# A change to a kernel

A Trainium2 kernel in Tile for eight cores. Each change is traced through the code before it is run; then its result is given, and at the end why.

## The inputs

From the reference program:

~~~python
kernel_name = 'mk_adaln_d1_jaxref_r4_572efa'
~~~

The reference program's inputs, by name, type and shape, before any split over the cores:

~~~text
L0_attn_x: bfloat16 [2, 2048, 256]
L0_attn_Wq: bfloat16 [256, 256]
L0_attn_bq: bfloat16 [256]
L0_attn_Wk: bfloat16 [256, 256]
L0_attn_bk: bfloat16 [256]
L0_attn_Wv: bfloat16 [256, 256]
L0_attn_bv: bfloat16 [256]
L0_attn_Wo: bfloat16 [256, 256]
L0_attn_bo: bfloat16 [256]
L0_ffn_w1: bfloat16 [8, 256, 128]
L0_ffn_b1: bfloat16 [8, 128]
L0_ffn_w2: bfloat16 [8, 128, 256]
L0_ffn_b2: bfloat16 [8, 256]
L0_ffn_centroids: bfloat16 [8, 256]
L0_ffn_w_route: bfloat16 [8, 256]
L0_c: bfloat16 [2, 256]
L0_wmod: bfloat16 [256, 1536]
~~~

## The kernel

This version passes the check below.

~~~python
from concourse import mybir, bass
from concourse.mybir import AxisListType, EngineType
from concourse.replica_groups import get_cc_xor_peer_info
F32 = mybir.dt.float32
BF = mybir.dt.bfloat16
A = mybir.AluOpType
ACT = mybir.ActivationFunctionType
def input_shard_spec():
    return {
        "L0_attn_x": ("core_a", ("core_b", "hbm"), None),
        "L0_c": ("core_a", None),
    }
def kernel(tc, ins, outs):
    nc = tc.nc
    V, S, P, T, SP = nc.vector, nc.scalar, nc.gpsimd, nc.tensor, nc.sync
    out = outs[0]
    groups = [list(range(8))]
    order = {EngineType.PE, EngineType.DVE, EngineType.Activation, EngineType.SP, EngineType.Pool}
    with (
        tc.sbuf_pool(name="k", bufs=1) as k,
        tc.sbuf_pool(name="w", bufs=2) as w,
        tc.psum_pool(name="ps", bufs=1) as ps,
    ):
        y = k.tile([128, 4, 256], BF, name="y")
        every = [k.tile([128, 8, 256], BF, name=f"every{t}") for t in range(4)]
        with tc.manual_schedule(engines=order):
            x = k.tile([128, 4, 256], BF, name="x")
            xv = ins["L0_attn_x"][0, :, :].rearrange("(p t) e -> p t e", t=4)
            rowc = k.tile([2, 128], BF, name="rowc")
            rows = k.tile([12, 128], BF, name="rows")
            wm = k.tile([128, 2, 1536], BF, name="wm")
            wmv = ins["L0_wmod"][:, :].rearrange("(k p) n -> p k n", p=128)
            wk = k.tile([128, 2, 256], BF, name="wk")
            wv = k.tile([128, 2, 256], BF, name="wv")
            wq = k.tile([128, 2, 256], BF, name="wq")
            wo = k.tile([128, 2, 256], BF, name="wo")
            brow = k.tile([128, 512], BF, name="brow")
            w1 = k.tile([128, 8, 2, 128], BF, name="w1")
            w2 = k.tile([128, 8, 256], BF, name="w2")
            b2 = k.tile([128, 256], BF, name="b2")
            cen = k.tile([8, 256], BF, name="cen")
            wr = k.tile([8, 256], BF, name="wr")
            def wnat(n):
                return ins[n][:, :].rearrange("(c p) i -> p c i", p=128)
            def halves(n):
                return ins[n][:].rearrange("(k p) -> k p", p=128)
            dma = SP.dma_start
            dum = k.tile([128, 512], BF, name="dum")
            V.memset(dum[:], 0.0)
            ones = k.tile([128, 128], BF, name="ones")
            pid = nc.vector.partition_id()
            r0 = nc.vector.snap((pid // 4) * 4)
            V.memset(ones[:], 1.0)
            V.memset(brow[:], 0.0)
            V.memset(b2[:], 0.0)
            gpad = k.tile([128, 4, 128], BF, name="gpad")
            V.memset(gpad[:], 0.0)
            sel = k.tile([128, 128], BF, name="sel")
            V.memset(sel[:], 0.0)
            V.memset(sel[0:1, :], 1.0)
            dma(out=x[:, 0:2, :], in_=xv[:, 0:2, :])
            dma(out=rowc[:], in_=ins["L0_c"][:, :].rearrange("b (k p) -> (b k) p", p=128))
            dma(out=x[:, 2:4, :], in_=xv[:, 2:4, :])
            dma(out=wk[:], in_=wnat("L0_attn_Wk"))
            dma(out=wv[:], in_=wnat("L0_attn_Wv"))
            dma(out=wm[:, :, 0:512], in_=wmv[:, :, 0:512])
            dma(out=brow[0:1, 0:256], in_=ins["L0_attn_bk"][:].unsqueeze(0))
            dma(out=brow[0:1, 256:512], in_=ins["L0_attn_bv"][:].unsqueeze(0))
            dma(out=wq[:], in_=wnat("L0_attn_Wq"))
            dma(out=rows[0:2, :], in_=halves("L0_attn_bq"))
            dma(out=rows[2:4, :], in_=halves("L0_attn_bo"))
            dma(out=rows[4:12, :], in_=ins["L0_ffn_b1"][:, :])
            dma(out=wm[:, :, 512:1536], in_=wmv[:, :, 512:1536])
            dma(out=wo[:], in_=wnat("L0_attn_Wo"))
            dma(out=cen[:], in_=ins["L0_ffn_centroids"][:, :])
            dma(out=wr[:], in_=ins["L0_ffn_w_route"][:, :])
            dma(out=w2[:], in_=ins["L0_ffn_w2"][:, :, :].rearrange("e h d -> h e d"))
            dma(out=b2[0:8, :], in_=ins["L0_ffn_b2"][:, :])
            dma(out=w1[:], in_=ins["L0_ffn_w1"][:, :, :].rearrange("e (p k) h -> p e k h", k=2))
            warm = k.tile([128, 1], F32, name="warm")
            S.activation(warm[:], ones[:, 0:1], ACT.Exp)
            ident = k.tile([128, 128], BF, name="ident")
            P.memset(ident[:], 0.0)
            P.affine_select(out=ident[:], in_=ident[:], compare_op=A.not_equal, fill=1.0, base=0,
                            pattern=[[-1, 128]], channel_multiplier=1)
            mhalf = k.tile([128, 4], F32, name="mhalf")
            P.memset(mhalf[:], -0.5)
            mask = k.tile([128, 8, 16], F32, name="mask")
            P.memset(mask[:], 1.0)
            P.affine_select(out=mask[:], in_=mask[:], compare_op=A.is_ge, fill=0.0, base=0,
                            pattern=[[-16, 8], [0, 16]], channel_multiplier=1)
            P.affine_select(out=mask[:], in_=mask[:], compare_op=A.is_ge, fill=0.0, base=15,
                            pattern=[[16, 8], [0, 16]], channel_multiplier=-1)
            kvp = ps.tile([128, 512], F32, tag="m", bufs=2, name="kvp")
            idle = [kvp, True]
            def dummies(n, cols=256):
                for _ in range(n):
                    c = 512 if idle[1] else cols
                    T.matmul(idle[0][:, 0:c], dum[:, 0:128], dum[:, 0:c], start=idle[1], stop=False, skip_group_check=True)
                    idle[1] = False
            dummies(4, 512)
            def ln_stats(src, nt, nm, before_aggr=None, between=None, before_eps=None):
                st = w.tile([128, nt, 6], F32, name="st" + nm)
                mv = w.tile([128, nt, 2], F32, name="mv" + nm)
                for i in range(nt):
                    if i == 1 and between:
                        between()
                    V.bn_stats(st[:, i, :], src[:, i, :])
                if before_aggr:
                    before_aggr()
                for i in range(nt):
                    V.bn_aggr(mv[:, i, :], st[:, i, :])
                if before_eps:
                    before_eps()
                ve = w.tile([128, nt], F32, name="ve" + nm)
                V.tensor_scalar(ve[:], mv[:, :, 1], 1e-5, None, op0=A.add)
                rs = w.tile([128, nt], F32, name="rs" + nm)
                P.tensor_tensor(rs[:], ve[:], mhalf[:, 0:nt], op=A.pow)
                return mv, rs
            def norm(dst, src, mv, rs, i):
                V.tensor_scalar(dst[:, i, :], src[:, i, :], mv[:, i, 0:1], rs[:, i:i + 1], op0=A.subtract, op1=A.mult)
            hT = k.tile([128, 2, 512], BF, name="hT")
            aff1 = k.tile([128, 4], F32, name="aff1")
            ln, xns, kvs_, ems = {}, {}, {}, {}
            def norm1(t):
                xns[t] = k.tile([128, 1, 256], BF, name=f"xn{t}")
                mv, rs = ln[t // 2]
                V.tensor_scalar(xns[t][:, 0, :], x[:, t, :], mv[:, t % 2, 0:1], rs[:, t % 2:t % 2 + 1], op0=A.subtract, op1=A.mult)
            xps = {}
            def flip(t):
                xps[t] = ps.tile([128, 2, 128], BF, tag="tp", bufs=2, name="xp")
                for kk in range(2):
                    T.transpose(xps[t][:, kk, :], xns[t][:, 0, kk * 128:kk * 128 + 128], ident[:])
            def modulate(t):
                sl = slice(t * 128, t * 128 + 128)
                for kk in range(2):
                    if t % 2:
                        S.activation(hT[:, kk, sl], xps[t][:, kk, :], ACT.Identity, bias=aff1[:, kk:kk + 1], scale=aff1[:, 2 + kk:3 + kk])
                    else:
                        V.tensor_scalar(hT[:, kk, sl], xps[t][:, kk, :], aff1[:, 2 + kk:3 + kk], aff1[:, kk:kk + 1], op0=A.mult, op1=A.add)
            def mod_mm(chunks, nm, step=1):
                n = len(chunks) * 2
                mp = ps.tile([128, n, 2], F32, tag="m", bufs=2, name="mp" + nm)
                for j in range(n):
                    base = chunks[j // 2] * 256
                    cols = slice(base + (j % 2) * 128, base + (j % 2) * 128 + 128) if step == 1 else slice(base + j % 2, base + 256, 2)
                    for kk in range(2):
                        T.matmul(mp[:, j, :], wm[:, kk, cols], shl[:, kk, :], start=(kk == 0), stop=(kk == 1))
                return mp
            cTp = ps.tile([128, 2], BF, tag="m", bufs=2, name="cTp")
            T.transpose(cTp[:], rowc[:], ident[0:2, 0:2])
            cT = k.tile([128, 2], F32, name="cT")
            th = k.tile([128, 2], F32, name="th")
            ln[0] = ln_stats(x[:, 0:2, :], 2, "a0", lambda: V.tensor_copy(cT[:], cTp[:]))
            S.activation(th[:], cT[:], ACT.Tanh, scale=0.5)
            s2 = k.tile([128, 2], F32, name="s2")
            shl = k.tile([128, 2, 2], BF, name="shl")
            V.scalar_tensor_tensor(s2[:], th[:], 1.0, cT[:], op0=A.add, op1=A.mult)
            def mid_a():
                V.tensor_copy(shl[:, :, 0], s2[:])
            def mid_b():
                V.tensor_tensor(shl[:, :, 1], s2[:], shl[:, :, 0], op=A.subtract)
            ln[1] = ln_stats(x[:, 2:4, :], 2, "a1", mid_b, mid_a, lambda: norm1(0))
            norm1(1)
            wkvT = k.tile([128, 2, 512], BF, name="wkvT")
            dummies(4)
            for i, wt in enumerate((wk, wv)):
                tp = ps.tile([128, 2, 256], BF, tag="AB"[i], bufs=2, name="tpkv")
                for c in range(2):
                    for kk in range(2):
                        T.transpose(tp[:, kk, c * 128:c * 128 + 128], wt[:, c, kk * 128:kk * 128 + 128], ident[:])
                S.copy(wkvT[:, :, i * 256:i * 256 + 256], tp[:])
            dummies(1)
            mpa = mod_mm((0, 1), "a")
            flip(0)
            dummies(1)
            flip(1)
            m_a = k.tile([128, 4], F32, name="m_a")
            V.tensor_reduce(m_a[:], mpa[:], axis=AxisListType.X, op=A.add)
            V.tensor_scalar(aff1[:, 2:4], m_a[:, 2:4], 0.5, 1.0, op0=A.mult, op1=A.add)
            V.tensor_scalar(aff1[:, 0:2], m_a[:, 0:2], 0.5, None, op0=A.mult)
            modulate(0)
            norm1(2)
            norm1(3)
            allst = k.tile([128, 8, 66], BF, name="allst")
            exchange = tc.collective(replica_groups=groups, shared_outs=[allst[:]], sems=1)
            cc = exchange.__enter__()
            Vt = k.tile([128, 4, 256], BF, name="Vt")
            Rt = k.tile([128, 4, 256], BF, name="Rt")
            Et = k.tile([128, 4, 256], BF, name="Et")
            def state(t):
                for src in (Rt, Et):
                    for g in range(2):
                        gs = slice(g * 128, g * 128 + 128)
                        T.matmul(kvp[:, gs], Vt[:, t, gs], src[:, t, gs], start=False, stop=False, skip_group_check=True)
                    for g in range(2):
                        gs = slice(g * 128, g * 128 + 128)
                        T.matmul(kvp[:, 256 + g:257 + g], src[:, t, gs], ones[:, 0:1], start=False, stop=(t == 3 and src is Et), skip_group_check=True)
            def project_bias(b):
                kv = [ps.tile([128, 2, 256], F32, tag=tag, bufs=2, name="kv" + tag) for tag in "AB"]
                for t in (b, b + 2):
                    kvs_[t] = [kv[0][:, t // 2, :], kv[1][:, t // 2, :]]
                for i in range(2):
                    T.matmul(kv[i][:], sel[:], brow[:, i * 256:i * 256 + 256].unsqueeze(1).to_broadcast([128, 2, 256]), start=True, stop=False, skip_group_check=True)
            def project(t):
                for i in range(2):
                    for kk in range(2):
                        T.matmul(kvs_[t][i], hT[:, kk, t * 128:t * 128 + 128], wkvT[:, kk, i * 256:i * 256 + 256], start=False, stop=(kk == 1), skip_group_check=True)
            ems = {}
            def feat_min(t):
                ems[t] = w.tile([128, 256], BF, name="em")
                V.tensor_scalar(ems[t][:], kvs_[t][0], 0.0, None, op0=A.min)
            def feat_max(t):
                V.tensor_scalar(Rt[:, t, :], kvs_[t][0], 0.0, None, op0=A.max)
            def feat_act(t):
                S.copy(Vt[:, t, :], kvs_[t][1])
                S.activation(Et[:, t, :], ems[t][:], ACT.Exp)
            t1 = k.tile([128, 2, 512], BF, name="t1")
            QT = k.tile([128, 2, 512], BF, name="QT")
            mone = k.tile([128, 1], F32, name="mone")
            P.memset(mone[:], -1.0)
            wqT = k.tile([128, 2, 256], BF, name="wqT")
            rcol = k.tile([128, 12], F32, name="rcol")
            bq1 = k.tile([128, 2], F32, name="bq1")
            eqs, qps = {}, {}
            tpq_ = []
            def q_weights():
                tpq = ps.tile([128, 2, 256], BF, tag="m", bufs=2, name="tpq")
                tpq_.append(tpq)
                for c in range(2):
                    for kk in range(2):
                        T.transpose(tpq[:, kk, c * 128:c * 128 + 128], wq[:, c, kk * 128:kk * 128 + 128], ident[:])
            def q_bias():
                rowT = ps.tile([128, 12], BF, tag="m", bufs=2, name="rowT")
                T.transpose(rowT[:], rows[:], ident[0:12, 0:12])
                rowT_.append(rowT)
            rowT_ = []
            def q_bias2():
                S.copy(rcol[:], rowT_[0][:])
                P.tensor_scalar(bq1[:], rcol[:, 0:2], 1.0, None, op0=A.add)
            def q_mm(h):
                hs = slice(h * 256, h * 256 + 256)
                for c in range(2):
                    qps[h, c] = ps.tile([128, 256], F32, tag=("tp", "B")[h], bufs=2, name="qp")
                    for kk in range(2):
                        T.matmul(qps[h, c][:], wqT[:, kk, c * 128:c * 128 + 128], hT[:, kk, hs], start=(kk == 0), stop=(kk == 1))
            def q_evac(h, c):
                hs = slice(h * 256, h * 256 + 256)
                if c == 0:
                    S.activation(t1[:, 0, hs], qps[h, 0][:], ACT.Identity, bias=bq1[:, 0:1])
                else:
                    V.tensor_scalar(t1[:, 1, hs], qps[h, 1][:], bq1[:, 1:2], None, op0=A.add)
            def q_exp(h):
                hs = slice(h * 256, h * 256 + 256)
                eqs[h] = w.tile([128, 2, 256], BF, name="eq")
                V.tensor_scalar(eqs[h][:], t1[:, :, hs], 1.0, None, op0=A.min)
                S.activation(eqs[h][:], eqs[h][:], ACT.Exp, bias=mone[:])
            def q_max(h):
                hs = slice(h * 256, h * 256 + 256)
                V.tensor_tensor(QT[:, :, hs], t1[:, :, hs], eqs[h][:], op=A.max)
            woT = k.tile([128, 2, 256], BF, name="woT")
            dga = k.tile([128, 2, 128], BF, name="dga")
            dgb = k.tile([128, 2, 128], BF, name="dgb")
            wos = k.tile([128, 2, 256], BF, name="wos")
            aff2 = k.tile([128, 4], F32, name="aff2")
            m_r = k.tile([128, 4, 2], F32, name="m_r")
            gab = k.tile([128, 2, 2], F32, name="gab")
            sgn = k.tile([128, 2, 2], F32, name="sgn")
            gboc = k.tile([128, 2], F32, name="gboc")
            def mod_gates():
                mp = ps.tile([128, 4, 2], F32, tag="m", bufs=2, name="mpg")
                for j in range(4):
                    base = (2, 5)[j // 2] * 256 + (j % 2) * 128
                    for kk in range(2):
                        T.matmul(mp[:, j, :], wm[:, kk, base:base + 128], shl[:, kk, :], start=(kk == 0), stop=(kk == 1))
                return mp
            def mod_gates2(mp):
                V.tensor_reduce(m_r[:, 0:2].rearrange("p a b -> p (a b)"), mp[:], axis=AxisListType.X, op=A.add)
                g = m_r[:, 0:2, :]
                P.tensor_scalar(sgn[:], g, 0.0, 0.5, op0=A.is_ge, op1=A.subtract)
                P.tensor_tensor(gab[:], sgn[:], g, op=A.mult)
                P.tensor_scalar(gab[:], gab[:], 2.0, 0.5, op0=A.mult, op1=A.max)
                P.tensor_tensor(gab[:], gab[:], sgn[:], op=A.mult)
                P.tensor_tensor(wos[:], wo[:], gab[:, 0, :].unsqueeze(2).to_broadcast([128, 2, 256]), op=A.mult)
            def mod_ffn():
                mp = ps.tile([128, 4, 2], F32, tag="m", bufs=2, name="mpf")
                for j in range(4):
                    base = (3, 4)[j // 2] * 256
                    for kk in range(2):
                        T.matmul(mp[:, j, :], wm[:, kk, base + j % 2:base + 256:2], shl[:, kk, :], start=(kk == 0), stop=(kk == 1))
                return mp
            def mod_ffn2(mp):
                V.tensor_reduce(m_r[:, 2:4].rearrange("p a b -> p (a b)"), mp[:], axis=AxisListType.X, op=A.add)
            def aff2_cols():
                P.tensor_scalar(aff2[:, 0:2], m_r[:, 2, :], 0.5, None, op0=A.mult)
                P.tensor_scalar(aff2[:, 2:4], m_r[:, 3, :], 0.5, 1.0, op0=A.mult, op1=A.add)
            def diag(dst, cols):
                P.tensor_tensor(dst[:], ident[:].unsqueeze(1).to_broadcast([128, 2, 128]), cols.unsqueeze(2).to_broadcast([128, 2, 128]), op=A.mult)
            tpo_ = []
            def wo_T_mm():
                tpo = ps.tile([128, 2, 256], BF, tag="B", bufs=2, name="tpo")
                tpo_.append(tpo)
                for c in range(2):
                    for kk in range(2):
                        T.transpose(tpo[:, kk, c * 128:c * 128 + 128], wos[:, c, kk * 128:kk * 128 + 128], ident[:])
            gb = k.tile([128, 256], F32, name="gb")
            def gb_rows():
                gbp = ps.tile([128, 256], F32, tag="B", bufs=2, name="gbp")
                for c in range(2):
                    T.matmul(gbp[:, c * 128:c * 128 + 128], ones[:], dgb[:, c, :], start=True, stop=True)
                S.copy(gb[:], gbp[:])
            w2g = k.tile([128, 8, 256], BF, name="w2g")
            b2g = k.tile([128, 256], BF, name="b2g")
            def w2_gate(lo, hi):
                for e in range(lo, hi):
                    P.tensor_tensor(w2g[:, e, :], w2[:, e, :], gb[:], op=A.mult)
            csq = k.tile([8, 256], F32, name="csq")
            css = k.tile([8, 1], F32, name="css")
            crn = k.tile([8, 1], F32, name="crn")
            cn = k.tile([8, 256], BF, name="cn")
            rT = k.tile([128, 2, 16], BF, name="rT")
            def router1():
                S.activation(csq[:], cen[:], ACT.Square, accum_out=css[:])
                P.tensor_scalar(css[:], css[:], 1e-24, None, op0=A.max)
                P.tensor_tensor(crn[:], css[:], mhalf[0:8, 0:1], op=A.pow)
            def router2():
                tpr = ps.tile([128, 2, 16], BF, tag="tp", bufs=2, name="tpr")
                for kk in range(2):
                    T.transpose(tpr[:, kk, 0:8], wr[:, kk:256:2], ident[0:8, 0:8])
                    T.transpose(tpr[:, kk, 8:16], cn[:, kk:256:2], ident[0:8, 0:8])
                S.copy(rT[:], tpr[:])
            project_bias(0)
            dummies(1)
            modulate(1)
            project(0)
            q_bias()
            feat_min(0)
            feat_max(0)
            feat_act(0)
            q_bias2()
            flip(2)
            project_bias(1)
            flip(3)
            project(1)
            modulate(2)
            modulate(3)
            feat_min(1)
            feat_max(1)
            feat_act(1)
            project(2)
            mpg = mod_gates()
            mod_gates2(mpg)
            state(0)
            project(3)
            feat_min(2)
            feat_max(2)
            feat_act(2)
            state(1)
            q_weights()
            P.tensor_tensor(gboc[:], rcol[:, 2:4], gab[:, 0, :], op=A.mult)
            feat_min(3)
            feat_max(3)
            feat_act(3)
            S.copy(wqT[:], tpq_[0][:])
            state(2)
            state(3)
            q_mm(0)
            q_mm(1)
            diag(dga, gboc[:])
            st = k.tile([128, 66], BF, name="kvst")
            for q in range(4):
                qs = slice(q * 32, q * 32 + 32)
                o = st[qs, 0:64].rearrange("p (g d) -> p g d", g=2)
                i_ = kvp[qs, 0:256].rearrange("p (g d) -> p g d", g=2)[:, :, q * 32:q * 32 + 32]
                V.tensor_copy(o, i_)
            V.tensor_copy(st[:, 64:66], kvp[:, 256:258])
            (recv,) = cc.sems
            inc = cc.remote_dma_broadcast_einops(allst[:], st[:], remote_sem=recv, repeat="R p f -> S p R f")
            cc.wait_inc(recv, inc, acquire=[allst[:]])
            exchange.__exit__(None, None, None)
            idle[:] = [ps.tile([128, 512], F32, tag="m", bufs=2, name="zeros"), True]
            q_evac(0, 0)
            q_evac(0, 1)
            mpf = mod_ffn()
            q_evac(1, 0)
            q_exp(0)
            q_evac(1, 1)
            wo_T_mm()
            mod_ffn2(mpf)
            S.copy(woT[:], tpo_[0][:])
            q_exp(1)
            aff2_cols()
            acc = []
            for h in range(2):
                ac = ps.tile([128, 2, 256], F32, tag="A", bufs=2, name=f"acc{h}")
                acc.append(ac)
                for i in range(2):
                    T.matmul(ac[:, i, :], ident[:], x[:, 2 * h + i, :], start=(i == 0), stop=False, skip_group_check=True)
                    for c in range(2):
                        T.matmul(ac[:, i, c * 128:c * 128 + 128], ones[:], dga[:, c, :], start=False, stop=False, skip_group_check=True)
            dummies(4)
            ksb = k.tile([128, 2, 8], BF, name="ksb")
            kss = k.tile([128, 2], F32, name="kss")
            V.tensor_reduce(kss[:], allst[:, bass.ds(r0, 4), 64:66].rearrange("p r f -> p f r"), axis=AxisListType.X, op=A.add)
            V.tensor_tensor(ksb[:], kss[:].unsqueeze(2).to_broadcast([128, 2, 8]),
                            mask[:, :, 0].unsqueeze(1).to_broadcast([128, 2, 8]), op=A.mult)
            q_max(0)
            dps = []
            def den_mm(h):
                dp = ps.tile([128, 2, 16], F32, tag="m", bufs=2, name="dp")
                dps.append(dp)
                for i in range(2):
                    t = 2 * h + i
                    for g in range(2):
                        T.matmul(dp[:, i, g * 8:g * 8 + 8], QT[:, g, t * 128:t * 128 + 128], ksb[:, g, :], start=True, stop=True)
            den_mm(0)
            diag(dgb, gab[:, 1, :])
            gb_rows()
            router1()
            dummies(7)
            w2_gate(0, 4)
            kvs = k.tile([128, 2, 32], F32, name="kvs")
            V.tensor_reduce(kvs[:].rearrange("p g d -> p (g d)"), allst[:, bass.ds(r0, 4), 0:64].rearrange("p r f -> p f r"), axis=AxisListType.X, op=A.add)
            kvb = k.tile([128, 2, 4, 32], BF, name="kvb")
            m32 = mask[:].rearrange("p (q a) d -> p q (a d)", a=2)
            des, drs, Zs, zps = [], [], [], []
            def den1(h):
                de = w.tile([128, 2, 16], F32, name="de")
                V.tensor_scalar(de[:], dps[h][:], 1e-6, None, op0=A.add)
                des.append(de)
            def den2(h):
                dr = w.tile([128, 2, 16], F32, name="dr")
                V.reciprocal(dr[:], des[h][:])
                drs.append(dr)
            def den3(h):
                Z = w.tile([128, 2, 16, 16], BF, name="Z")
                Zs.append(Z)
                V.tensor_copy(Z[:, 0], drs[h][:, 0].unsqueeze(2).to_broadcast([128, 16, 16]))
                S.copy(Z[:, 1], drs[h][:, 1].unsqueeze(2).to_broadcast([128, 16, 16]))
                zp = ps.tile([128, 2, 256], F32, tag="B", bufs=2, name="zp")
                zps.append(zp)
                for i in range(2):
                    for g in range(2):
                        T.matmul(zp[:, g, i * 128:i * 128 + 128], Z[:, i, g * 8:g * 8 + 8].rearrange("p h d -> p (h d)"), ident[:], start=True, stop=True)
            M = k.tile([128, 2, 256], BF, name="M")
            mp = ps.tile([128, 2, 256], F32, tag="tp", bufs=2, name="mprod")
            den1(0)
            den2(0)
            den3(0)
            for g in range(2):
                V.tensor_tensor(kvb[:, g], kvs[:, g].unsqueeze(1).to_broadcast([128, 4, 32]), m32, op=A.mult)
                T.matmul(mp[:, g, :], kvb[:, g].rearrange("p q d -> p (q d)"), woT[:, g, :], start=True, stop=True)
            S.copy(M[:], mp[:])
            q_max(1)
            den_mm(1)
            def attend1(h):
                qz = w.tile([128, 2, 256], BF, name="qz")
                V.tensor_tensor(qz[:], zps[h][:], QT[:, :, h * 256:h * 256 + 256], op=A.mult)
                return qz
            def attend2(h, qz):
                for i in range(2):
                    for g in range(2):
                        T.matmul(acc[h][:, i, :], qz[:, g, i * 128:i * 128 + 128], M[:, g, :], start=False, stop=False, skip_group_check=True)
            dummies(3)
            qz0 = attend1(0)
            attend2(0, qz0)
            den1(1)
            den2(1)
            dummies(1)
            den3(1)
            dummies(7)
            S.activation(warm[:], QT[:, 1, 0:1], ACT.Gelu)
            h2T = k.tile([128, 2, 512], BF, name="h2T")
            nmr = k.tile([128, 2], F32, name="nmr")
            def ln2(h):
                return ln_stats(acc[h], 2, "b")
            xn2 = {}
            def norm2(h, mv, rs, tiles=(0, 1)):
                if tiles[0] == 0:
                    xn2[h] = w.tile([128, 2, 256], BF, name="xn2")
                xn = xn2[h]
                if h == 0:
                    V.scalar_tensor_tensor(nmr[:], mv[:, :, 0], -1.0, rs[:], op0=A.mult, op1=A.mult)
                for i in tiles:
                    if h == 0:
                        S.activation(xn[:, i, :], acc[h][:, i, :], ACT.Identity, bias=nmr[:, i:i + 1], scale=rs[:, i:i + 1])
                    else:
                        norm(xn, acc[h], mv, rs, i)
            xp2 = {}
            def flip2(h):
                xp2[h] = [ps.tile([128, 256], BF, tag="B", bufs=2, name="xp2") for _ in range(2)]
                for i in range(2):
                    for kk in range(2):
                        T.transpose(xp2[h][kk][:, i * 128:i * 128 + 128], xn2[h][:, i, kk:256:2], ident[:])
            def modulate2(h, kk):
                sl = slice(h * 256, h * 256 + 256)
                if kk:
                    S.activation(h2T[:, 1, sl], xp2[h][1][:], ACT.Identity, bias=aff2[:, 1:2], scale=aff2[:, 3:4])
                else:
                    V.tensor_scalar(h2T[:, 0, sl], xp2[h][0][:], aff2[:, 2:3], aff2[:, 0:1], op0=A.mult, op1=A.add)
            ges = [k.tile([128, 8, 256], BF, name=f"ge{h}") for h in range(2)]
            def up(h, e):
                sl = slice(h * 256, h * 256 + 256)
                hp = ps.tile([128, 256], F32, tag="m" if (8 * h + e) % 3 == 2 else "tp", bufs=2, name="hp")
                for kk in range(2):
                    T.matmul(hp[:], w1[:, e, kk, :], h2T[:, kk, sl], start=(kk == 0), stop=(kk == 1))
                S.activation(ges[h][:, e, :], hp[:], ACT.Gelu, bias=rcol[:, 4 + e:5 + e])
            def route_sq(h):
                sl = slice(h * 256, h * 256 + 256)
                sq = w.tile([128, 2, 256], BF, name="sq")
                V.tensor_tensor(sq[:], h2T[:, :, sl], h2T[:, :, sl], op=A.mult)
                return sq
            def route_mm(h, sq):
                lp = ps.tile([128, 2, 17], F32, tag="m", bufs=2, name="lp")
                for i in range(2):
                    t = 2 * h + i
                    for kk in range(2):
                        T.matmul(lp[:, i, 0:16], h2T[:, kk, t * 128:t * 128 + 128], rT[:, kk, :], start=(kk == 0), stop=(kk == 1))
                    for kk in range(2):
                        T.matmul(lp[:, i, 16:17], sq[:, kk, i * 128:i * 128 + 128], ones[:, 0:1], start=(kk == 0), stop=(kk == 1))
                return lp
            def route_rn(lp):
                ss = w.tile([128, 2], F32, name="ss")
                V.tensor_scalar(ss[:], lp[:, :, 16], 1e-24, None, op0=A.max)
                rn = w.tile([128, 2], F32, name="rn")
                P.tensor_tensor(rn[:], ss[:], mhalf[:, 0:2], op=A.pow)
                lps = w.tile([128, 2, 16], F32, name="lps")
                V.tensor_copy(lps[:], lp[:, :, 0:16])
                return lps, rn
            def route2(h, lp, rn):
                L = w.tile([128, 2, 8], F32, name="L")
                m8 = w.tile([128, 2, 8], F32, name="m8")
                for i in range(2):
                    V.scalar_tensor_tensor(L[:, i, :], lp[:, i, 8:16], rn[:, i:i + 1], lp[:, i, 0:8], op0=A.mult, op1=A.add)
                for i in range(2):
                    V.max(m8[:, i, :], L[:, i, :])
                mk = w.tile([128, 2, 8], F32, name="mk")
                mid = w.tile([128, 2], F32, name="mid")
                V.tensor_tensor(mid[:], m8[:, :, 0], m8[:, :, 1], op=A.add)
                V.tensor_tensor(mk[:], L[:], m8[:, :, 1:2].to_broadcast([128, 2, 8]), op=A.is_ge)
                dd = w.tile([128, 2, 8], F32, name="dd")
                V.scalar_tensor_tensor(dd[:], mid[:].unsqueeze(2).to_broadcast([128, 2, 8]), -0.5, L[:], op0=A.mult, op1=A.add)
                return dd, mk
            def route_tanh(dd):
                gt = w.tile([128, 2, 8], F32, name="gt")
                S.activation(gt[:], dd[:], ACT.Tanh)
                return gt
            def route3(h, gt, mk):
                gu = w.tile([128, 2, 8], F32, name="gu")
                gs_ = w.tile([128, 2], F32, name="gsum")
                for i in range(2):
                    V.scalar_tensor_tensor(gu[:, i, :], gt[:, i, :], 1.0, mk[:, i, :], op0=A.add, op1=A.mult, accum_out=gs_[:, i:i + 1])
                gr = w.tile([128, 2], F32, name="gr")
                V.reciprocal(gr[:], gs_[:])
                V.tensor_tensor(gpad[:, 2 * h:2 * h + 2, 0:8], gu[:], gr[:].unsqueeze(2).to_broadcast([128, 2, 8]), op=A.mult)
            def gbias(h):
                gTp = ps.tile([128, 2, 128], BF, tag="m", bufs=2, name="gTp")
                for i in range(2):
                    T.transpose(gTp[:, i, :], gpad[:, 2 * h + i, :], ident[:])
                gT = w.tile([128, 2, 128], BF, name="gT")
                V.tensor_copy(gT[:], gTp[:])
                return gT
            def gates(t, q):
                gp = ps.tile([128, 4, 128], F32, tag="B", bufs=2, name="gp")
                for j in range(4):
                    e = 4 * q + j
                    T.matmul(gp[:, j, :], gpad[:, t, e:e + 1].to_broadcast([128, 128]), ident[:], start=True, stop=True)
                hg = w.tile([128, 4, 128], BF, name="hg", bufs=4)
                V.tensor_tensor(hg[:], gp[:], ges[t // 2][:, 4 * q:4 * q + 4, (t % 2) * 128:(t % 2) * 128 + 128], op=A.mult)
                return hg
            def down(t, q, hg):
                a = acc[t // 2][:, t % 2, :]
                for j in range(4):
                    T.matmul(a, hg[:, j, :], w2g[:, 4 * q + j, :], start=False, stop=(q == 1 and j == 3), skip_group_check=True)
            def downb(t, gT):
                T.matmul(acc[t // 2][:, t % 2, :], gT[:, t % 2, :], b2g[:], start=False, stop=False, skip_group_check=True)
            def finish(t):
                S.copy(y[:, t, :], acc[t // 2][:, t % 2, :])
            a0 = ln_stats(acc[0], 2, "b")
            attend2(1, attend1(1))
            V.tensor_scalar(cn[:], cen[:], crn[:], None, op0=A.mult)
            dummies(3)
            norm2(0, *a0)
            router2()
            dummies(1)
            a1 = ln_stats(acc[1], 2, "b")
            flip2(0)
            modulate2(0, 0)
            modulate2(0, 1)
            idle[:] = [acc[0][:].rearrange("p i d -> p (i d)"), False]
            dummies(4)
            up(0, 0)
            sq0 = route_sq(0)
            up(0, 1)
            norm2(1, *a1, tiles=(0,))
            lp0 = route_mm(0, sq0)
            up(0, 2)
            rn0 = route_rn(lp0)
            norm2(1, *a1, tiles=(1,))
            dummies(1)
            up(0, 3)
            dummies(1)
            flip2(1)
            up(0, 4)
            dd0, mk0 = route2(0, *rn0)
            modulate2(1, 1)
            modulate2(1, 0)
            dummies(1)
            up(0, 5)
            gt0 = route_tanh(dd0)
            sq1 = route_sq(1)
            route3(0, gt0, mk0)
            dummies(1)
            up(0, 6)
            lp1 = route_mm(1, sq1)
            w2_gate(4, 7)
            up(0, 7)
            dummies(2)
            h00 = gates(0, 0)
            rn1 = route_rn(lp1)
            w2_gate(7, 8)
            P.tensor_tensor(b2g[:], b2[:], gb[:], op=A.mult)
            up(1, 0)
            h10 = gates(1, 0)
            up(1, 1)
            dd1, mk1 = route2(1, *rn1)
            down(0, 0, h00)
            up(1, 2)
            gt1 = route_tanh(dd1)
            gT0 = gbias(0)
            h01 = gates(0, 1)
            down(1, 0, h10)
            route3(1, gt1, mk1)
            up(1, 3)
            h11 = gates(1, 1)
            downb(0, gT0)
            downb(1, gT0)
            up(1, 4)
            down(0, 1, h01)
            h20 = gates(2, 0)
            up(1, 5)
            down(1, 1, h11)
            gT1 = gbias(1)
            up(1, 6)
            h30 = gates(3, 0)
            up(1, 7)
            finish(0)
            finish(1)
            downb(2, gT1)
            downb(3, gT1)
            down(2, 0, h20)
            h21 = gates(2, 1)
            down(3, 0, h30)
            h31 = gates(3, 1)
            down(2, 1, h21)
            finish(2)
            dummies(1)
            down(3, 1, h31)
            finish(3)
        ov = out[:, :, :].rearrange("b (q p t) e -> p (b q) t e", q=4, p=128)
        with tc.collective(replica_groups=groups, shared_outs=[e[:] for e in every], sems=4) as cc:
            for arm in tc.SwitchCoreId([EngineType.Pool, EngineType.SP], n=128):
                me = arm.logical % 8
                if me == 0:
                    cc.wait_entry_barrier(synchronizes=[e[:] for e in every])
                    tot = sum(bin(get_cc_xor_peer_info(arm.logical, r).peer_dma_mask).count("1") for r in range(1, 8))
                    for t in range(4):
                        SP.dma_start(out=ov[:, 0, t, :], in_=y[:, t, :])
                        cc.wait_inc(cc.sems[t], tot, acquire=[every[t][:]])
                        SP.dma_start(out=ov[:, 1:8, t, :], in_=every[t][:, 1:8, :])
                else:
                    peer = get_cc_xor_peer_info(arm.logical, me)
                    for t in range(4):
                        cc.remote_dma(every[t][:, me, :], y[:, t, :], remote_sem=cc.sems[t], pid=peer.peer_pid,
                                      routing_id=peer.peer_routing_id, dma_engine_mask=peer.peer_dma_mask)
~~~

## The check

Each version is built for the chip and then run in the instruction-level simulator with its race detector on. The run must end, and the outputs must be finite and agree with the reference within bounds. A version can fail by a data race, a semaphore race, a deadlock, NaN or inf, wrong values, a read of memory that it has not written, or a refusal by the build. The simulator fills memory that was never written with NaN and refuses most reads of bytes that still belong to an earlier tile. Tile gives a tile its slot at its first write; tiles of one tag take their slots in the order in which the code first writes them, while other ready work may be reordered; a deadlock over slots is found when the kernel is built.

## Change 1, to the kernel above

~~~diff
--- before.py
+++ after.py
@@ -250,10 +250,12 @@
                     S.activation(t1[:, 0, hs], qps[h, 0][:], ACT.Identity, bias=bq1[:, 0:1])
                 else:
                     V.tensor_scalar(t1[:, 1, hs], qps[h, 1][:], bq1[:, 1:2], None, op0=A.add)
-            def q_exp(h):
+            def q_min(h):
                 hs = slice(h * 256, h * 256 + 256)
                 eqs[h] = w.tile([128, 2, 256], BF, name="eq")
                 V.tensor_scalar(eqs[h][:], t1[:, :, hs], 1.0, None, op0=A.min)
+            def q_exp(h):
+                hs = slice(h * 256, h * 256 + 256)
                 S.activation(eqs[h][:], eqs[h][:], ACT.Exp, bias=mone[:])
             def q_max(h):
                 hs = slice(h * 256, h * 256 + 256)
@@ -383,13 +385,11 @@
             q_evac(0, 1)
             mpf = mod_ffn()
             q_evac(1, 0)
+            q_min(0)
             q_exp(0)
             q_evac(1, 1)
             wo_T_mm()
-            mod_ffn2(mpf)
             S.copy(woT[:], tpo_[0][:])
-            q_exp(1)
-            aff2_cols()
             acc = []
             for h in range(2):
                 ac = ps.tile([128, 2, 256], F32, tag="A", bufs=2, name=f"acc{h}")
@@ -398,10 +398,12 @@
                     T.matmul(ac[:, i, :], ident[:], x[:, 2 * h + i, :], start=(i == 0), stop=False, skip_group_check=True)
                     for c in range(2):
                         T.matmul(ac[:, i, c * 128:c * 128 + 128], ones[:], dga[:, c, :], start=False, stop=False, skip_group_check=True)
-            dummies(4)
+            dummies(3)
             ksb = k.tile([128, 2, 8], BF, name="ksb")
             kss = k.tile([128, 2], F32, name="kss")
             V.tensor_reduce(kss[:], allst[:, bass.ds(r0, 4), 64:66].rearrange("p r f -> p f r"), axis=AxisListType.X, op=A.add)
+            q_min(1)
+            q_exp(1)
             V.tensor_tensor(ksb[:], kss[:].unsqueeze(2).to_broadcast([128, 2, 8]),
                             mask[:, :, 0].unsqueeze(1).to_broadcast([128, 2, 8]), op=A.mult)
             q_max(0)
@@ -414,15 +416,17 @@
                     for g in range(2):
                         T.matmul(dp[:, i, g * 8:g * 8 + 8], QT[:, g, t * 128:t * 128 + 128], ksb[:, g, :], start=True, stop=True)
             den_mm(0)
-            diag(dgb, gab[:, 1, :])
-            gb_rows()
-            router1()
-            dummies(7)
-            w2_gate(0, 4)
             kvs = k.tile([128, 2, 32], F32, name="kvs")
             V.tensor_reduce(kvs[:].rearrange("p g d -> p (g d)"), allst[:, bass.ds(r0, 4), 0:64].rearrange("p r f -> p f r"), axis=AxisListType.X, op=A.add)
             kvb = k.tile([128, 2, 4, 32], BF, name="kvb")
             m32 = mask[:].rearrange("p (q a) d -> p q (a d)", a=2)
+            P.tensor_tensor(kvb[:].rearrange("p g q d -> p g (q d)").rearrange("p g (q d) -> p g q d", q=4), kvs[:].unsqueeze(2).to_broadcast([128, 2, 4, 32]), m32.unsqueeze(1).to_broadcast([128, 2, 4, 32]), op=A.mult)
+            mod_ffn2(mpf)
+            diag(dgb, gab[:, 1, :])
+            router1()
+            aff2_cols()
+            dummies(5)
+            w2_gate(0, 1)
             des, drs, Zs, zps = [], [], [], []
             def den1(h):
                 de = w.tile([128, 2, 16], F32, name="de")
@@ -437,61 +441,78 @@
                 Zs.append(Z)
                 V.tensor_copy(Z[:, 0], drs[h][:, 0].unsqueeze(2).to_broadcast([128, 16, 16]))
                 S.copy(Z[:, 1], drs[h][:, 1].unsqueeze(2).to_broadcast([128, 16, 16]))
+            def zmm(h):
                 zp = ps.tile([128, 2, 256], F32, tag="B", bufs=2, name="zp")
                 zps.append(zp)
                 for i in range(2):
                     for g in range(2):
-                        T.matmul(zp[:, g, i * 128:i * 128 + 128], Z[:, i, g * 8:g * 8 + 8].rearrange("p h d -> p (h d)"), ident[:], start=True, stop=True)
+                        T.matmul(zp[:, g, i * 128:i * 128 + 128], Zs[h][:, i, g * 8:g * 8 + 8].rearrange("p h d -> p (h d)"), ident[:], start=True, stop=True)
             M = k.tile([128, 2, 256], BF, name="M")
             mp = ps.tile([128, 2, 256], F32, tag="tp", bufs=2, name="mprod")
             den1(0)
             den2(0)
             den3(0)
             for g in range(2):
-                V.tensor_tensor(kvb[:, g], kvs[:, g].unsqueeze(1).to_broadcast([128, 4, 32]), m32, op=A.mult)
                 T.matmul(mp[:, g, :], kvb[:, g].rearrange("p q d -> p (q d)"), woT[:, g, :], start=True, stop=True)
             S.copy(M[:], mp[:])
             q_max(1)
+            zmm(0)
             den_mm(1)
-            def attend1(h):
-                qz = w.tile([128, 2, 256], BF, name="qz")
-                V.tensor_tensor(qz[:], zps[h][:], QT[:, :, h * 256:h * 256 + 256], op=A.mult)
+            gb_rows()
+            def attend1(t):
+                i = t % 2
+                qz = w.tile([128, 2, 128], BF, name="qz", bufs=4)
+                V.tensor_tensor(qz[:], zps[t // 2][:, :, i * 128:i * 128 + 128], QT[:, :, t * 128:t * 128 + 128], op=A.mult)
                 return qz
-            def attend2(h, qz):
-                for i in range(2):
-                    for g in range(2):
-                        T.matmul(acc[h][:, i, :], qz[:, g, i * 128:i * 128 + 128], M[:, g, :], start=False, stop=False, skip_group_check=True)
+            def attend2(t, qz):
+                for g in range(2):
+                    T.matmul(acc[t // 2][:, t % 2, :], qz[:, g, :], M[:, g, :], start=False, stop=False, skip_group_check=True)
+            sts, mvs, ves, rss, nms, xn2 = {}, {}, {}, {}, {}, {}
+            def ln_a(t):
+                sts[t] = w.tile([128, 6], F32, name="st2", bufs=4)
+                V.bn_stats(sts[t][:], acc[t // 2][:, t % 2, :])
+            def ln_b(t):
+                mvs[t] = w.tile([128, 2], F32, name="mv2", bufs=4)
+                V.bn_aggr(mvs[t][:], sts[t][:])
+            def ln_c(t):
+                ves[t] = w.tile([128, 1], F32, name="ve2", bufs=4)
+                V.tensor_scalar(ves[t][:], mvs[t][:, 1:2], 1e-5, None, op0=A.add)
+                rss[t] = w.tile([128, 1], F32, name="rs2", bufs=4)
+                P.tensor_tensor(rss[t][:], ves[t][:], mhalf[:, 0:1], op=A.pow)
+            def ln_d(t):
+                xn2[t] = w.tile([128, 256], BF, name="xn2", bufs=4)
+                if t < 2:
+                    nms[t] = w.tile([128, 1], F32, name="nm2", bufs=2)
+                    V.scalar_tensor_tensor(nms[t][:], mvs[t][:, 0:1], -1.0, rss[t][:], op0=A.mult, op1=A.mult)
+                    S.activation(xn2[t][:], acc[0][:, t, :], ACT.Identity, bias=nms[t][:], scale=rss[t][:])
+                else:
+                    V.tensor_scalar(xn2[t][:], acc[1][:, t % 2, :], mvs[t][:, 0:1], rss[t][:], op0=A.subtract, op1=A.mult)
             dummies(3)
             qz0 = attend1(0)
+            qz1 = attend1(1)
             attend2(0, qz0)
+            attend2(1, qz1)
+            ln_a(0)
             den1(1)
+            ln_b(0)
+            ln_a(1)
+            ln_c(0)
             den2(1)
-            dummies(1)
+            ln_b(1)
             den3(1)
-            dummies(7)
+            ln_c(1)
+            dummies(2)
+            zmm(1)
             S.activation(warm[:], QT[:, 1, 0:1], ACT.Gelu)
+            w2_gate(1, 3)
             h2T = k.tile([128, 2, 512], BF, name="h2T")
-            nmr = k.tile([128, 2], F32, name="nmr")
-            def ln2(h):
-                return ln_stats(acc[h], 2, "b")
-            xn2 = {}
-            def norm2(h, mv, rs, tiles=(0, 1)):
-                if tiles[0] == 0:
-                    xn2[h] = w.tile([128, 2, 256], BF, name="xn2")
-                xn = xn2[h]
-                if h == 0:
-                    V.scalar_tensor_tensor(nmr[:], mv[:, :, 0], -1.0, rs[:], op0=A.mult, op1=A.mult)
-                for i in tiles:
-                    if h == 0:
-                        S.activation(xn[:, i, :], acc[h][:, i, :], ACT.Identity, bias=nmr[:, i:i + 1], scale=rs[:, i:i + 1])
-                    else:
-                        norm(xn, acc[h], mv, rs, i)
             xp2 = {}
-            def flip2(h):
-                xp2[h] = [ps.tile([128, 256], BF, tag="B", bufs=2, name="xp2") for _ in range(2)]
-                for i in range(2):
-                    for kk in range(2):
-                        T.transpose(xp2[h][kk][:, i * 128:i * 128 + 128], xn2[h][:, i, kk:256:2], ident[:])
+            def flip2(t):
+                h = t // 2
+                if t % 2 == 0:
+                    xp2[h] = [ps.tile([128, 256], BF, tag="B", bufs=2, name="xp2") for _ in range(2)]
+                for kk in range(2):
+                    T.transpose(xp2[h][kk][:, (t % 2) * 128:(t % 2) * 128 + 128], xn2[t][:, kk:256:2], ident[:])
             def modulate2(h, kk):
                 sl = slice(h * 256, h * 256 + 256)
                 if kk:
@@ -576,15 +597,25 @@
                 T.matmul(acc[t // 2][:, t % 2, :], gT[:, t % 2, :], b2g[:], start=False, stop=False, skip_group_check=True)
             def finish(t):
                 S.copy(y[:, t, :], acc[t // 2][:, t % 2, :])
-            a0 = ln_stats(acc[0], 2, "b")
-            attend2(1, attend1(1))
+            dummies(4)
+            ln_d(0)
+            ln_d(1)
+            qz2 = attend1(2)
+            qz3 = attend1(3)
             V.tensor_scalar(cn[:], cen[:], crn[:], None, op0=A.mult)
-            dummies(3)
-            norm2(0, *a0)
+            attend2(2, qz2)
+            attend2(3, qz3)
+            ln_a(2)
+            ln_b(2)
+            ln_a(3)
+            ln_c(2)
+            ln_b(3)
+            ln_c(3)
             router2()
-            dummies(1)
-            a1 = ln_stats(acc[1], 2, "b")
+            dummies(2)
             flip2(0)
+            dummies(2)
+            flip2(1)
             modulate2(0, 0)
             modulate2(0, 1)
             idle[:] = [acc[0][:].rearrange("p i d -> p (i d)"), False]
@@ -592,18 +623,18 @@
             up(0, 0)
             sq0 = route_sq(0)
             up(0, 1)
-            norm2(1, *a1, tiles=(0,))
+            ln_d(2)
             lp0 = route_mm(0, sq0)
             up(0, 2)
             rn0 = route_rn(lp0)
-            norm2(1, *a1, tiles=(1,))
+            ln_d(3)
             dummies(1)
             up(0, 3)
-            dummies(1)
-            flip2(1)
+            flip2(2)
+            flip2(3)
+            modulate2(1, 1)
             up(0, 4)
             dd0, mk0 = route2(0, *rn0)
-            modulate2(1, 1)
             modulate2(1, 0)
             dummies(1)
             up(0, 5)
@@ -613,7 +644,7 @@
             dummies(1)
             up(0, 6)
             lp1 = route_mm(1, sq1)
-            w2_gate(4, 7)
+            w2_gate(3, 7)
             up(0, 7)
             dummies(2)
             h00 = gates(0, 0)
@@ -621,31 +652,31 @@
             w2_gate(7, 8)
             P.tensor_tensor(b2g[:], b2[:], gb[:], op=A.mult)
             up(1, 0)
-            h10 = gates(1, 0)
+            h01 = gates(0, 1)
             up(1, 1)
             dd1, mk1 = route2(1, *rn1)
             down(0, 0, h00)
             up(1, 2)
             gt1 = route_tanh(dd1)
             gT0 = gbias(0)
-            h01 = gates(0, 1)
-            down(1, 0, h10)
+            h10 = gates(1, 0)
+            downb(0, gT0)
+            downb(1, gT0)
+            down(0, 1, h01)
+            finish(0)
             route3(1, gt1, mk1)
             up(1, 3)
             h11 = gates(1, 1)
-            downb(0, gT0)
-            downb(1, gT0)
             up(1, 4)
-            down(0, 1, h01)
+            down(1, 0, h10)
             h20 = gates(2, 0)
             up(1, 5)
             down(1, 1, h11)
             gT1 = gbias(1)
             up(1, 6)
+            finish(1)
             h30 = gates(3, 0)
             up(1, 7)
-            finish(0)
-            finish(1)
             downb(2, gT1)
             downb(3, gT1)
             down(2, 0, h20)
~~~

### Trace

1. Hunks, in order.
   - `q_exp` splits into `q_min` (V, allocates `eqs[h]`) and `q_exp` (S, in place).
   - `mod_ffn2(mpf)`, `q_exp(1)` and `aff2_cols()` leave their places. `dummies(4)` becomes 3. `q_min(1)`/`q_exp(1)` land after the `kss` reduce.
   - After `den_mm(0)`: `diag(dgb)`, `gb_rows`, `router1`, `dummies(7)`, `w2_gate(0, 4)` go out. The `kvs` reduce follows at once, then one P multiply for `kvb`, `mod_ffn2`, `diag(dgb)`, `router1`, `aff2_cols`, `dummies(5)`, `w2_gate(0, 1)`.
   - `zmm` splits from `den3`; the V multiply for `kvb` goes; `gb_rows()` lands after `den_mm(1)`.
   - `attend1`/`attend2` and the second layer norm work per tile (`qz`, `st2`, `mv2`, `ve2`, `rs2`, `xn2` with bufs=4, `nm2` with 2). `w2_gate(1, 3)` follows `zmm(1)`.
   - `flip2` works per tile; `ln_d(2)` and `ln_d(3)` replace the two `norm2(1, *a1, ...)` calls in their places; `modulate2(1, 1)` moves ahead of `up(0, 4)`; `w2_gate(3, 7)` replaces `(4, 7)`.
   - In the tail, `h01`, `h10`, `downb`, `finish(0)` and `finish(1)` change places.

2. `q_min`/`q_exp`. `q_min(0)` writes `eqs[0]` from `t1[:, :, 0:256]`, after `q_evac(0, 0)` and `q_evac(0, 1)`. `q_min(1)` follows both evacuations of h=1. `q_max(0)` and `q_max(1)` each come after their `q_exp`. Tag `eq` has two slots for two tiles. The unused `hs` in `q_exp` does nothing. This closes on `eqs[h][:]` being written under that name before both readers.

3. Tag `m`, two banks. Can `den_mm(0)` get a bank now that `mod_ffn2(mpf)` comes after it? First writes run `mpf`, then `zeros` (by `dummies(3)`), then `dp`. `zeros` stays live up to the later dummies, so `dp` needs the bank of `mpf`, whose only reader is the V reduce in `mod_ffn2`. V reaches it through the `kss` reduce, `q_min(1)`, the `ksb` product, `q_max(0)` and the `kvs` reduce. `q_max(0)` needs S's `q_exp(0)`, and S needs PE only for `tpo`, issued before `den_mm(0)`. None of these needs `dp`; its first reader, `den1(0)`, stands after `mod_ffn2`. PE stalls, V goes on, and the bank comes free: no cycle among the printed queues. A builder demanding a slot in strict global order would object, but the stated rule leaves other ready work free to proceed.

4. The `kvb` multiply on P. Output: `kvb` regrouped to `(q d)` and split back, [128, 2, 4, 32]. Inputs: `kvs` [128, 2, 32] broadcast along q, and `m32` [128, 4, 32] broadcast along g. All three are in SBUF, which matters because the Trainium skill's PSUM page gives GpSimd no PSUM access. `kvs` is written by the reduce just above, and the mask by P at the start. Each lane uses its own partition, so the cross-core hazard between Pool instructions does not apply. The matmuls into `mp` then read `kvb[:, g]` after it is complete. Values equal those of the removed V lines.

5. The rest of that P run: `diag(dgb, gab[:, 1, :])` has `gab` from `mod_gates2`. `router1` reads `css` from the S square. `aff2_cols` reads `m_r[:, 2]` and `m_r[:, 3]`, which `mod_ffn2` has just written. These are covered.

6. `w2_gate(0, 1)`, next. Its body for e=0 is `P.tensor_tensor(w2g[:, e, :], w2[:, e, :], gb[:], op=A.mult)`. Who writes `gb`? It is declared `gb = k.tile([128, 256], F32, name="gb")` with no memset. Its only writer is `S.copy(gb[:], gbp[:])` inside `gb_rows`. Every call of `gb_rows` has to be found: the old one, before `w2_gate(0, 4)`, is on a minus line. The new one is after `zmm(0)` and `den_mm(1)`. The code order is therefore `diag(dgb)`, `router1`, `aff2_cols`, `dummies(5)`, `w2_gate(0, 1)`, `den1(0)` … `den_mm(1)`, `gb_rows()`.

7. Could dependency tracking turn this round? Dependencies follow traced access order: the multiply comes first, so it has no producer to wait for, and the later `S.copy` has a write-after-read edge behind it. Waits added by Tile can only hold the copy back until the multiply has read. Defining `gb_rows` earlier as a function writes nothing; only the call does. No earlier access fills `gb`, and pool `k` has bufs=1 with a tile name of its own. On every schedule P reads 256 fp32 per partition that nothing has written. The tile has not even had its first write, so it has no slot filled in its name.

8. If that read were let through, `w2g[:, 0, :]` would hold NaN. `w2_gate(1, 3)`, `(3, 7)` and `(7, 8)` never rewrite e=0, and `down(t, 0, ...)` at j=0 would spread it into every `acc`. The read itself comes before any such output.

9. Tag `B`. Order: `tpo`, `zp` for h=0, `gbp`, `zp` for h=1, then the pair `xp2`. `tpo` is drained by the `woT` copy, `gbp` by its own copy, and `zp` 0 by `attend1(0)` and `attend1(1)`. `zp` 1 is read by `attend1(2)` and `attend1(3)` before `flip2(0)` allocates its pair. `flip2(2)` comes after both `modulate2(0, ...)`. No cycle.

10. Per-tile norm. t=0: `attend2(0)` writes `acc[0][:, 0, :]`, then `ln_a(0)`, `ln_b(0)`, `ln_c(0)`, `ln_d(0)` in that order. t=1 has `ln_a`, `ln_b`, `ln_c` ahead of `ln_d(1)`. t=3 has its `ln_d(3)` before `flip2(3)`. The stats tiles have four slots for four tiles. `qz` takes 512 bytes × 4, where it had 1024 × 2, and `xn2` likewise; the added statistics are tens of bytes.

11. Tail. `hg` has four slots: `h00`, `h01`, `h10`, `h11`, then `h20` after `down(0, 0, h00)`. `finish(0)` follows `downb(0)`, `down(0, 0)` and `down(0, 1)`, so tile 0 is complete. `finish(1)` follows `down(1, 1, h11)`. Later dummies into `acc[0]` add zeros. Exchange semaphores are untouched.

12. Weighing. The slot question over `mpf` is the only competing worry, and it closes through V's queue. The read of `gb` ahead of its sole writer is certain on every schedule and is met before any NaN can reach an output. Forecast: the version fails at `w2_gate(0, 1)`, a read of a tile never written.

Verdict before the run: it reads memory that it has not written, or goes out of bounds (chance of passing: 3 in 100).

### Result

The version read memory that it had not written, or went out of bounds.

~~~text
concourse.bass_interp.WorkerFailure: Worker process crashed during simulation: 1 (exit code 1), 2 (exit code 1), 3 (exit code 1), 4 (exit code 1), 5 (exit code 1), 6 (exit code 1), 7 (exit code 1), 8 (exit code 1)
Worker 1 raised RuntimeError: Attempt to read data for sbuf tensor gb_278 (id: 72) accessed memory that's uninitialized
(The other workers' errors are in this exception's `raised`, and on stderr.)
~~~

## Trying a fix

Step 6 found this fault: the uninitialized `gb_278` (id 72) in Worker 1's RuntimeError is the `gb` that `w2_gate(0, 1)` reads before `gb_rows()` fills it. The listed crashes cover workers 1 to 8. Gating expert 0 straight after that call keeps the delayed `gb_rows()`.

~~~diff
--- before.py
+++ after.py
@@ -427,5 +427,4 @@
             aff2_cols()
             dummies(5)
-            w2_gate(0, 1)
             des, drs, Zs, zps = [], [], [], []
             def den1(h):
@@ -460,4 +459,5 @@
             den_mm(1)
             gb_rows()
+            w2_gate(0, 1)
             def attend1(t):
                 i = t % 2
~~~

Every `w2_gate` call now follows the `S.copy` that fills `gb`, and the ranges (0, 1), (1, 3), (3, 7), (7, 8) still cover all eight experts before `down` reads them. No tile or bank is added. Pool waits for `gb` before `ln_c(0)`, but `gb_rows` needs nothing from that later Pool work. The remaining risk is a second fault in the reordered tail that the early crash hid. Chance of passing: 88 in 100.

The patched version passed the check.

The pass confirms the cause and that all of change 1's other moves run together. The patch cures the fault (it was not run on a chip): the multiply for e=0 now follows the only writer of `gb`. It gives up that multiply's place ahead of `den1(0)`. Folding it into the later gate call as `w2_gate(0, 3)` is another place that the code shows.

## Why change 1 failed

A tile must be written before it is read, and Tile's dependency tracking can make the read wait only on a writer that comes before it in code order. The rule comes from the check's statement on unwritten memory and from the order of the calls. In the first kernel `gb_rows()` stood ahead of `w2_gate(0, 4)`, which protected the multiply.

A chip would be harmed too (not run): P would multiply by whatever bytes lay there.

The trace in hindsight. Steps 6 and 7 decided it: the single writer of `gb`, the single call of `gb_rows`, and the read traced ahead of it.

Step 3 is false in "S needs PE only for `tpo`": S's queue up to `q_exp(0)` does not need `tpo`. It needs `qps[0, 0]` and `qps[1, 0]`, read by `q_evac(0, 0)` and `q_evac(1, 0)`. Those matmuls are issued earlier still, so the closure stands.

Step 3 also left the builder's handling of the `mpf` bank partly open. The first run reached simulation, so no slot deadlock was found, and the patched version keeps that order and passes. The trace named no second fault, and the patched run showed none.

To carry over. When a change moves a write or a read of a tile, also one inside a helper's call, find each read and confirm that a write of the same bytes comes before it in code order. Dependency tracking cannot supply a writer that is traced later.
